# A change to a kernel

A Trainium2 kernel in raw Bass. Each change is traced through the code before it is run; then its result is given, and at the end why.

## The kernel

This version passes the check below. Lines that stand in the diff are not repeated here, as marked.

~~~python
from contextlib import ExitStack
import concourse.bass as bass
from concourse import mybir
F32 = mybir.dt.float32
F32R = mybir.dt.float32r
I32 = mybir.dt.int32
ALU = mybir.AluOpType
ACT = mybir.ActivationFunctionType
AX_X = mybir.AxisListType.X
P = 128
# ... lines 11 to 16 stand in the diff
    DFF = w1.shape[1]
    NK = D // P
    NJ = S // P
    NT = B * NJ
    NF = DFF // P
    TOP = S // 8
    SLOTS = B * TOP
    PER_EXPERT = VOCAB // E
    assert (NK, NJ, SLOTS) == (2, 2, P)
    x_tiles = x.rearrange("b (j p) d -> p (b j) d", p=P)
    out_tiles = out.rearrange("b (j p) d -> p (b j) d", p=P)
    wT_tiles = wT.rearrange("e (k p) r -> e p k r", p=P)
    w1_tiles = w1.rearrange("(k p) f -> p k f", p=P)
    w2_tiles = w2.rearrange("(f p) d -> p f d", p=P)
    with ExitStack() as ctx:
        def sb(name, shape, dt=F32):
            return ctx.enter_context(nc.sbuf_tensor(name, shape, dt))
        def psum(name, shape):
            return ctx.enter_context(nc.psum_tensor(name, shape, F32))
        def sem(name):
            return ctx.enter_context(nc.semaphore(name))
        x_in = sb("x_in", [P, NT, D])
        tok = sb("tok", [P, NT], I32)
        wT_in = sb("wT_in", [P, E, NK, D])
        w1_in = sb("w1_in", [P, NK, DFF])
        w2_in = sb("w2_in", [P, NF, D])
        wr_all = sb("wr_all", [P, D])
        br_all = sb("br_all", [P, 1])
# ... lines 45 to 51 stand in the diff
        minus_half = sb("minus_half", [P, NT])
        at_least = sb("at_least", [P, E + 1, NT])
        mask = sb("mask", [P, E, NT])
        w_hi = sb("w_hi", [P, E, NK, D], F32R)
        w_lo = sb("w_lo", [P, E, NK, D], F32R)
        stats = sb("stats", [P, NT, 6])
# ... lines 58 to 63 stand in the diff
        silu = sb("silu", [P, 2, NK, S])
        gu = sb("gu", [P, E, NK, S])
        gu_hi = sb("gu_hi", [P, E, NK, S], F32R)
        gu_lo = sb("gu_lo", [P, E, NK, S], F32R)
        x1 = sb("x1", [P, NT, D])
        stats2 = sb("stats2", [P, NJ, 6])
# ... lines 70 to 109 stand in the diff
        d_wr = sem("d_wr")
        d_b = sem("d_b")
        d_w1 = sem("d_w1")
        d_w2 = sem("d_w2")
        d_out = sem("d_out")
        s_iota = sem("s_iota")
        s_const = sem("s_const")
        s_half = sem("s_half")
        s_geq = sem("s_geq")
        s_mask = sem("s_mask")
        s_whi = sem("s_whi")
        s_wlo = [sem(f"s_wlo{e}") for e in range(E)]
        s_stats = sem("s_stats")
        s_mean = sem("s_mean")
        s_veps = sem("s_veps")
        s_rstd = sem("s_rstd")
        s_xn = sem("s_xn")
        s_xTps = sem("s_xTps")
        s_xhi = sem("s_xhi")
        s_xlo = sem("s_xlo")
        s_h = sem("s_h")
        s_silu = sem("s_silu")
        s_gu = sem("s_gu")
        s_ghi = sem("s_ghi")
        s_glo = sem("s_glo")
        s_y = sem("s_y")
        s_x1 = sem("s_x1")
        s_stats2 = sem("s_stats2")
        s_mean2 = sem("s_mean2")
        s_veps2 = sem("s_veps2")
        s_rstd2 = sem("s_rstd2")
        s_xn2 = sem("s_xn2")
        s_base = sem("s_base")
        s_logit = sem("s_logit")
# ... lines 144 to 152 stand in the diff
        s_gather = sem("s_gather")
# ... lines 154 to 162 stand in the diff
        s_g = sem("s_g")
        s_ffn = sem("s_ffn")
# ... lines 165 to 171 stand in the diff
        block = ctx.enter_context(nc.Block())
        @block.sync
        def _(sp):
            sp.dma_start(x_in[:, 0:NJ, :], x_tiles[:, 0:NJ, :]).then_inc(d_x[0], 16)
            sp.dma_start(wT_in[:, 1], wT_tiles[1]).then_inc(d_wT[1], 16)
            sp.dma_start(tok[:, :], tokens).then_inc(d_tok, 16)
            sp.dma_start(x_in[:, NJ:2 * NJ, :], x_tiles[:, NJ:2 * NJ, :]).then_inc(d_x[1], 16)
            sp.dma_start(wT_in[:, 3], wT_tiles[3]).then_inc(d_wT[3], 16)
            sp.dma_start(br_all[:, :], br.partition_broadcast(P)).then_inc(d_wr, 16)
            sp.dma_start(wr_all[:, :], wr.partition_broadcast(P)).then_inc(d_wr, 16)
            for b in range(2, B):
                sp.dma_start(x_in[:, NJ * b:NJ * b + NJ, :], x_tiles[:, NJ * b:NJ * b + NJ, :]).then_inc(d_x[b], 16)
            sp.dma_start(b1_cols[:, :], b1).then_inc(d_b, 16)
            sp.dma_start(b2_row[:, :], b2).then_inc(d_b, 16)
# ... lines 186 to 192 stand in the diff
        def _(pe):
            def transpose_xn(b):
                pe.wait_ge(s_xn, b + 1)
                wait(pe, s_xlo, b)
                for k in range(NK):
                    for j in range(NJ):
                        mm = pe.transpose(xT_ps[:, k, P * j:P * j + P], xn[:, j, P * k:P * k + P], ident[:, :])
                mm.then_inc(s_xTps, 1)
            def layer1(b, e):
                u = E * b + e
                pe.wait_ge(s_xlo, b + 1)
                if isinstance(b, int) and b == 0:
                    pe.wait_ge(s_wlo[e], 1)
                wait(pe, s_gu, u - 1)
                for f in range(NK):
                    rows = slice(P * f, P * f + P)
                    n = 0
                    for k in range(NK):
                        for w, v in ((w_hi, xT_hi), (w_hi, xT_lo), (w_lo, xT_hi)):
                            mm = pe.matmul(h_ps[e % 2][:, f, :], w[:, e, k, rows], v[:, b, k, :],
                                           start=(n == 0), stop=(n == 3 * NK - 1))
                            n += 1
                mm.then_inc(s_h, 1)
            def layer2(b, e):
                u = E * b + e
                pe.wait_ge(s_glo, u + 1)
                wait(pe, s_x1, NJ * (u - 1))
                for j in range(NJ):
                    cols = slice(P * j, P * j + P)
                    n = 0
                    for k in range(NK):
                        for g, w in ((gu_hi, w_hi), (gu_hi, w_lo), (gu_lo, w_hi)):
                            mm = pe.matmul(y_ps[e % 2][:, j, :], g[:, e, k, cols], w[:, e, k, :],
                                           start=(n == 0), stop=(n == 3 * NK - 1))
# ... lines 227 to 249 stand in the diff
                if not last:
                    transpose_xn(b + 1)
                layer1(b, 3)
                layer2(b, 1)
                if not last:
                    layer1(b + 1, 0)
                if not first:
                    logit_row(b - 1)
                layer2(b, 2)
# ... lines 259 to 266 stand in the diff
            layer1(0, 1)
            pe.wait_ge(s_const, 3)
            batch(0, first=True)
# ... lines 270 to 308 stand in the diff
            act.dma_start(wT_in[:, 2], wT_tiles[2]).then_inc(d_wT[2], 16)
            act.preload_act_table(ACT.Silu)
            def split_w(e):
                act.wait_ge(d_wT[e], 16)
                act.activation(w_hi[:, e], wT_in[:, e], ACT.Copy).then_inc(s_whi, 1)
# ... lines 314 to 372 stand in the diff
            pool.memset(minus_half[:, :], -0.5).then_inc(s_half, 1)
            def inverse_root(variance, shifted_var, target, shifted_signal, signal, count):
                pool.tensor_scalar(shifted_var, variance, EPS, None, ALU.add).then_inc(shifted_signal, 1)
                pool.wait_ge(shifted_signal, count)
                pool.tensor_tensor(target, shifted_var, minus_half[:, 0:target.shape[1]], ALU.pow).then_inc(signal, 1)
            def rstd_x(tiles, count):
                pool.wait_ge(s_mean, count)
                inverse_root(mean_var[:, tiles, 1], var_eps[:, tiles], rstd[:, tiles], s_veps, s_rstd, count)
            def rstd_x1(b):
                pool.wait_ge(s_mean2, b + 1)
                wait(pool, s_xn2, b)
                inverse_root(mean_var2[:, :, 1], var_eps2[:, :], rstd2[:, :], s_veps2, s_rstd2, b + 1)
            def split_w(e):
                pool.wait_ge(s_whi, e + 1)
                pool.tensor_tensor(w_lo[:, e], wT_in[:, e], w_hi[:, e].bitcast(F32), ALU.subtract).then_inc(s_wlo[e], 1)
            def low_part(b, e):
                u = E * b + e
                pool.wait_ge(s_ghi, u + 1)
                pool.tensor_tensor(gu_lo[:, e], gu[:, e], gu_hi[:, e].bitcast(F32),
# ... lines 392 to 398 stand in the diff
                    rstd_x1(b - 1)
                low_part(b, 2)
                low_part(b, 3)
                if not first:
                    add_base(b - 1)
                if not last:
                    low_part(b + 1, 0)
                    low_part(b + 1, 1)
            pool.wait_ge(s_half, 1)
            rstd_x(slice(0, NJ), 1)
# ... lines 409 to 415 stand in the diff
            for b in range(1, B - 1):
                batch(b)
            batch(B - 1, last=True)
            rstd_x1(B - 1)
            add_base(B - 1)
        @block.vector
        def _(dve):
            def statistics(source, st, mv, tiles, signal_st, count, signal):
                for j, t in enumerate(tiles):
                    dve.bn_stats(st[:, j, :], source[:, t, :]).then_inc(signal_st, 1)
                dve.wait_ge(signal_st, count)
                for j, t in enumerate(tiles):
                    aggr = dve.bn_aggr(mv[:, j, :], st[:, j, :])
                aggr.then_inc(signal, 1)
            def stats_x1(b):
                wait(dve, s_mean2, b)
                wait(dve, s_xn2, b)
                wait(dve, s_veps2, b)
# ... lines 434 to 441 stand in the diff
                                          ALU.subtract, ALU.mult)
# ... lines 443 to 462 stand in the diff
            def gate(b, e):
                u = E * b + e
                dve.wait_ge(s_silu, u + 1)
                wait(dve, s_glo, u - E + 1)
                dve.tensor_tensor(gu[:, e], silu[:, e % 2], h_ps[e % 2][:, :, :], ALU.mult).then_inc(s_gu, 1)
            def accumulate(b, e):
                u = E * b + e
                dve.wait_ge(s_y, u + 1)
                for j in range(NJ):
                    t = NJ * b + j
                    if e > 0:
                        dve.wait_ge(s_x1, NJ * (u - 1) + j + 1)
# ... lines 475 to 534 stand in the diff
            dve.tensor_scalar(ident[:, :], col_minus_row[:, 0:P], 0.0, None, ALU.is_equal).then_inc(s_const, 1)
            split_w(1)
            normalise_x(0)
            dve.memset(at_least[:, 0, :], 1.0).then_inc(s_geq, 1)
            dve.memset(at_least[:, E, :], 0.0).then_inc(s_geq, 1)
            dve.wait_ge(d_tok, 16)
            for e in range(1, E):
                dve.tensor_scalar(at_least[:, e, :], tok[:, :], float(e * PER_EXPERT), None,
                                  ALU.is_ge).then_inc(s_geq, 1)
            split_x(0)
            dve.wait_ge(s_geq, E + 1)
            dve.tensor_tensor(mask[:, :, :], at_least[:, 0:E, :], at_least[:, 1:E + 1, :],
                              ALU.subtract).then_inc(s_mask, 1)
            for b in range(1, B):
# ... lines 549 to 563 stand in the diff
            batch(B - 1, last=True)
# ... lines 565 to 601 stand in the diff
    from concourse.bass_utils import run_bass_kernel_spmd
    B, S, D = x.shape
    flat = np.ascontiguousarray
    arrays = {
        "x": flat(x),
        "tokens": flat(np.asarray(itok_BxS_13_99985).reshape(-1, P).T),
        "wT": flat(np.asarray(ctx_2048).transpose(0, 2, 1)),
        "wr": flat(np.asarray(L0_ffn_Wr).reshape(D)),
        "br": flat(L0_ffn_br),
        "w1": flat(L0_ffn_W1),
        "b1": flat(np.asarray(L0_ffn_b1).reshape(-1, P).T),
        "w2": flat(L0_ffn_W2),
        "b2": flat(np.asarray(L0_ffn_b2).reshape(1, D)),
    }
    nc = bacc.Bacc("TRN2", target_bir_lowering=False, num_devices=1)
    args = [nc.dram_tensor(f"in_{n}", a.shape, mybir.dt.from_np(a.dtype), kind="ExternalInput").ap()
            for n, a in arrays.items()]
    args.append(nc.dram_tensor("out", (B, S, D), F32, kind="ExternalOutput").ap())
    fused_layers(nc, *args)
    r = run_bass_kernel_spmd(nc, [{f"in_{n}": a for n, a in arrays.items()}], core_ids=[0])
    return r.results[0]["out"]
~~~

## The check

Each version is built for the chip and then run in the instruction-level simulator with its race detector on. The run must end, and the outputs must be finite and agree with the reference within bounds. A version can fail by a data race, a semaphore race, a deadlock, NaN or inf, wrong values, a read of memory that it has not written, or a refusal by the build. The simulator fills memory that was never written with NaN and refuses most reads of bytes that still belong to an earlier tile. The race detector takes semaphore waits and drains, with what follows from them, as order. Queue order serves between TensorE's matmuls and transposes, except in the row-tile case below; on another engine it does not order a compute instruction's write after an earlier compute instruction's read, whatever the distance. It also counts as data races, when nothing orders them, two engines on one PSUM bank and 32-partition quadrant, reads included; two matmuls from different row tiles of one tiling mode into one bank and quadrant; and two Pool instructions in which different Q7 cores both read or both write the same 16 partitions, the cores being counted from each operand's start partition. A wait on an engine's compute instruction covers its earlier compute instructions. Most reads of SBUF or PSUM bytes last written under another tensor's name are refused, padding included.

## Change 1, to the kernel above

~~~diff
--- before.py
+++ after.py
@@ -11,6 +11,8 @@
 VOCAB = 12500
 EPS = 1e-5
 NOT_CHOSEN = 1000.0
+WARM_START = 30
+WARM_RANK = 14
 def fused_layers(nc, x, tokens, wT, wr, br, w1, b1, w2, b2, out):
     B, S, D = x.shape
     E = wT.shape[0]
@@ -45,7 +47,10 @@
         b1_cols = sb("b1_cols", [P, NF])
         b2_row = sb("b2_row", [1, D])
         col_minus_row = sb("col_minus_row", [P, S], I32)
-        slot_of_batch = sb("slot_of_batch", [P, B, SLOTS], I32)
+        slot_iota = sb("slot_iota", [P, B, SLOTS], I32)
+        slot_of_batch = sb("slot_of_batch", [P, B, SLOTS])
+        same_batch = sb("same_batch", [P, SLOTS])
+        warm = sb("warm", [P, 2 * S], mybir.dt.bfloat16)
         ident = sb("ident", [P, P])
         earlier = sb("earlier", [P, NJ, S])
         ones = sb("ones", [P, P])
@@ -58,6 +63,7 @@
         mean_var = sb("mean_var", [P, NT, 2])
         var_eps = sb("var_eps", [P, NT])
         rstd = sb("rstd", [P, NT])
+        minus_mean = sb("minus_mean", [P, NT])
         xn = sb("xn", [P, NJ, D])
         xT_hi = sb("xT_hi", [P, B, NK, S], F32R)
         xT_lo = sb("xT_lo", [P, B, NK, S], F32R)
@@ -70,40 +76,38 @@
         mean_var2 = sb("mean_var2", [P, NJ, 2])
         var_eps2 = sb("var_eps2", [P, NJ])
         rstd2 = sb("rstd2", [P, NJ])
-        xn2 = sb("xn2", [P, NJ, D])
+        xn2 = sb("xn2", [P, NT, D])
         base = sb("base", [P, NT, D])
         product = sb("product", [P, NJ, D])
         logits = sb("logits", [P, NT])
         diag = sb("diag", [P, NJ, P])
-        above = sb("above", [P, NJ])
-        tied = sb("tied", [P, NJ])
+        above = sb("above", [P, NT])
+        tied = sb("tied", [P, NT])
         scratch_above = sb("scratch_above", [P, NJ, S])
         scratch_tied = sb("scratch_tied", [P, NJ, S])
-        rank = sb("rank", [P, NT])
-        slot_rank = sb("slot_rank", [P, NJ])
-        select = sb("select", [P, NJ, SLOTS])
+        select = sb("select", [P, NT, SLOTS])
         selectT = sb("selectT", [P, NT, P], F32R)
         top_logit = sb("top_logit", [P, B])
         shifted = sb("shifted", [P, NT])
-        expo = sb("expo", [P, NT])
-        expo_top = sb("expo_top", [P, NT])
-        expo_sum = sb("expo_sum", [P, B])
-        expo_inv = sb("expo_inv", [P, B])
-        weight = sb("weight", [P, NT])
+        expo = sb("expo", [P, 1])
+        expo_inv = sb("expo_inv", [P, 1])
+        weight = sb("weight", [P, 1])
         fxT = sb("fxT", [P, NK, SLOTS])
         gT = sb("gT", [P, NF, SLOTS])
-        ffn = sb("ffn", [P, D])
         ffn_hi = sb("ffn_hi", [P, D], F32R)
         ffn_lo = sb("ffn_lo", [P, D], F32R)
         result = sb("result", [P, NT, D])
         h_ps = [psum(f"h_ps{i}", [P, NK, S]) for i in range(2)]
         y_ps = [psum(f"y_ps{i}", [P, NJ, D]) for i in range(2)]
         xT_ps = psum("xT_ps", [P, NK, S])
-        logit_ps = psum("logit_ps", [P, S])
-        fxT_ps = psum("fxT_ps", [P, 2 * NK, SLOTS])
+        logit_ps = psum("logit_ps", [P, 2 * S])
+        fx_ps = psum("fx_ps", [P, 2 * S])
+        fxT_ps = fx_ps[:, 0:NK * SLOTS].rearrange("p (k s) -> p k s", k=NK)
+        shift_ps = xT_ps[:, 0, 0:1]
         selT_ps = psum("selT_ps", [P, 4, P])
-        ffn_ps = logit_ps
-        sum_ps = xT_ps[:, 0, 0:NT]
+        ffn_ps = logit_ps[:, 0:D]
+        sum_ps = logit_ps[:, D:D + 1]
+        out_ps = [h_ps[0], h_ps[1], y_ps[0], y_ps[1]]
         d_x = [sem(f"d_x{b}") for b in range(B)]
         d_tok = sem("d_tok")
         d_wT = [sem(f"d_wT{e}") for e in range(E)]
@@ -144,9 +148,7 @@
         s_diag = sem("s_diag")
         s_lrow = sem("s_lrow")
         s_count = sem("s_count")
-        s_rank = sem("s_rank")
         s_top = sem("s_top")
-        s_srank = sem("s_srank")
         s_select = sem("s_select")
         s_selT = sem("s_selT")
         s_selTsb = sem("s_selTsb")
@@ -154,9 +156,7 @@
         s_fx = sem("s_fx")
         s_shift = sem("s_shift")
         s_exp = sem("s_exp")
-        s_etop = sem("s_etop")
         s_sum = sem("s_sum")
-        s_esum = sem("s_esum")
         s_einv = sem("s_einv")
         s_weight = sem("s_weight")
         s_hid = sem("s_hid")
@@ -165,7 +165,15 @@
         s_fhi = sem("s_fhi")
         s_flo = sem("s_flo")
         s_add = sem("s_add")
+        s_warm = sem("s_warm")
+        s_slots = sem("s_slots")
+        s_same = sem("s_same")
+        s_same0 = sem("s_same0")
+        s_mmean = sem("s_mmean")
+        s_gathered = sem("s_gathered")
+        s_shifted = sem("s_shifted")
         s_res = sem("s_res")
+        s_res_act = sem("s_res_act")
         def wait(eng, semaphore, value):
             if not isinstance(value, int) or value > 0:
                 eng.wait_ge(semaphore, value)
@@ -186,7 +194,7 @@
             sp.dma_start(w1_in[:, :, :], w1_tiles).then_inc(d_w1, 16)
             sp.dma_start(w2_in[:, :, :], w2_tiles).then_inc(d_w2, 16)
             for b in range(B):
-                sp.wait_ge(s_res, NJ * b + NJ)
+                sp.wait_ge((s_res, s_res_act)[b % 2], b // 2 + 1)
                 sp.dma_start(out_tiles[:, NJ * b:NJ * b + NJ, :], result[:, NJ * b:NJ * b + NJ, :]).then_inc(d_out, 16)
             sp.wait_ge(d_out, 16 * B)
         @block.tensor
@@ -227,23 +235,38 @@
                             n += 1
                 mm.then_inc(s_y, 1)
             def logit_row(b):
-                pe.wait_ge(s_diag, b + 1)
+                pe.wait_ge(s_diag, NJ * (b + 1))
                 wait(pe, s_top, b)
                 for j in range(NJ):
                     mm = pe.matmul(logit_ps[:, P * j:P * j + P], ones[:, :], diag[:, j, :], start=True, stop=True)
                 mm.then_inc(s_lrow, 1)
             def gather(b):
                 pe.wait_ge(s_select, b + 1)
-                wait(pe, s_selTsb, b)
-                for j in range(NJ):
-                    mm = pe.transpose(selT_ps[:, j, :], select[:, j, :], ident[:, :])
-                mm.then_inc(s_selT, 1)
                 for k in range(NK):
                     for j in range(NJ):
-                        first = isinstance(b, int) and b == 0 and (k, j) == (0, 0)
-                        mm = pe.matmul(fxT_ps[:, k, :], xn2[:, j, P * k:P * k + P], select[:, j, :],
-                                       start=first, stop=False, skip_group_check=True)
+                        t = NJ * b + j
+                        mm = pe.matmul(fxT_ps[:, k, :], xn2[:, t, P * k:P * k + P], select[:, t, :],
+                                       start=(b == 0 and k == 0 and j == 0), stop=False, skip_group_check=True)
                 mm.then_inc(s_gather, 1)
+                pe.wait_ge(s_shift, b + 1)
+                for j in range(NJ):
+                    t = NJ * b + j
+                    mm = pe.matmul(shift_ps, select[:, t, :], shifted[:, t:t + 1], start=(b == 0 and j == 0), stop=False,
+                                   skip_group_check=True)
+                mm.then_inc(s_shifted, 1)
+            def transpose_select(b):
+                wait(pe, s_selTsb, b)
+                for j in range(NJ):
+                    mm = pe.transpose(selT_ps[:, j, :], select[:, NJ * b + j, :], ident[:, :])
+                mm.then_inc(s_selT, 1)
+            def put_base(b):
+                pe.wait_ge(s_base, b + 1)
+                for j in range(NJ):
+                    pe.matmul(out_ps[b][:, j, :], ident[:, :], base[:, NJ * b + j, :], start=(j == 0), stop=False,
+                              skip_group_check=True)
+            def keep_warm(n, bank):
+                for _ in range(n):
+                    pe.matmul(bank[:, :, :], warm[:, 0:P], warm[:, :], start=True, stop=True)
             def batch(b, first=False, last=False):
                 layer1(b, 2)
                 layer2(b, 0)
@@ -259,8 +282,8 @@
                 if not last:
                     layer1(b + 1, 1)
                 layer2(b, 3)
-                if not first:
-                    gather(b - 1)
+            pe.wait_ge(s_warm, 1)
+            keep_warm(WARM_START, xT_ps)
             pe.wait_ge(s_const, 1)
             transpose_xn(0)
             layer1(0, 0)
@@ -270,39 +293,58 @@
             for b in range(1, B - 1):
                 batch(b)
             batch(B - 1, last=True)
+            for b in range(B - 1):
+                gather(b)
+                transpose_select(b)
+            pe.wait_ge(s_x1, NJ * E * B)
+            for b in range(B - 1):
+                put_base(b)
             logit_row(B - 1)
+            put_base(B - 1)
+            pe.wait_ge(s_selTsb, B - 1)
+            keep_warm(WARM_RANK, selT_ps)
             gather(B - 1)
-            hid = [t[:, i, :] for t in (h_ps[0], h_ps[1], y_ps[0], y_ps[1]) for i in range(1)]
+            transpose_select(B - 1)
+            hid = (fx_ps[:, 0:SLOTS], selT_ps[:, 0, :], xT_ps[:, 0, 0:SLOTS])
             pe.wait_ge(s_fx, 1)
             pe.wait_ge(d_w1, 16)
             pe.wait_ge(d_w2, 16)
             pe.wait_ge(d_b, 32)
-            pe.wait_ge(s_top, B)
-            pe.matmul(ffn_ps[:, :], ones[0:1, :], b2_row[:, :], start=True, stop=False)
+            def ffn_in(f):
+                for k in range(NK):
+                    mm = pe.matmul(hid[f % 3], w1_in[:, k, P * f:P * f + P], fxT[:, k, :],
+                                   start=(k == 0), stop=(k == NK - 1))
+                mm.then_inc(s_hid, 1)
             def ffn_out(f):
                 pe.wait_ge(s_g, f + 1)
-                return pe.matmul(ffn_ps[:, :], gT[:, f, :], w2_in[:, f, :], start=False, stop=(f == NF - 1))
-            for f in range(NF):
-                wait(pe, s_g, f - 3)
-                for k in range(NK):
-                    mm = pe.matmul(hid[f % 4][:, 0:SLOTS], w1_in[:, k, P * f:P * f + P], fxT[:, k, :],
-                                   start=(k == 0), stop=(k == NK - 1))
-                mm.then_inc(s_hid, 1)
-                if f >= 2:
-                    ffn_out(f - 2)
-            ffn_out(NF - 2)
-            ffn_out(NF - 1).then_inc(s_ffn, 1)
-            pe.wait_ge(s_etop, 1)
-            pe.matmul(sum_ps, ones[:, :], expo_top[:, :], start=True, stop=True).then_inc(s_sum, 1)
+                return pe.matmul(ffn_ps, gT[:, f, :], w2_in[:, f, :], start=False, stop=(f == NF - 1))
+            ffn_in(0)
+            pe.wait_ge(s_exp, 1)
+            pe.wait_ge(s_same, 1)
+            pe.wait_ge(s_top, B)
+            pe.matmul(sum_ps, same_batch[:, :], expo[:, :], start=True, stop=True).then_inc(s_sum, 1)
             pe.wait_ge(s_selTsb, B)
+            ffn_in(1)
+            ffn_in(2)
+            pe.wait_ge(s_einv, 1)
+            pe.matmul(ffn_ps, ones[0:1, :], b2_row[:, :], start=True, stop=False)
+            for f in range(3, NF):
+                ffn_out(f - 3)
+                ffn_in(f)
+            for f in range(NF - 3, NF):
+                mm = ffn_out(f)
+            mm.then_inc(s_ffn, 1)
             pe.wait_ge(s_fhi, 1)
-            for t in range(NT):
-                bank = (h_ps[0], h_ps[1], y_ps[0], y_ps[1])[t // 2]
-                pe.matmul(bank[:, t % 2, :], selectT[:, t, :], ffn_hi[:, :], start=True, stop=False)
-                pe.wait_ge(s_flo, 1)
-                mm = pe.matmul(bank[:, t % 2, :], selectT[:, t, :], ffn_lo[:, :], start=False, stop=True)
-                if t % 2:
-                    mm.then_inc(s_add, 1)
+            for b in range(B):
+                for j in range(NJ):
+                    pe.matmul(out_ps[b][:, j, :], selectT[:, NJ * b + j, :], ffn_hi[:, :], start=False, stop=False,
+                              skip_group_check=True)
+                if b == 0:
+                    pe.wait_ge(s_flo, 1)
+                for j in range(NJ):
+                    mm = pe.matmul(out_ps[b][:, j, :], selectT[:, NJ * b + j, :], ffn_lo[:, :], start=False, stop=True,
+                                   skip_group_check=True)
+                mm.then_inc(s_add, 1)
         @block.scalar
         def _(act):
             act.dma_start(wT_in[:, 0], wT_tiles[0]).then_inc(d_wT[0], 16)
@@ -314,59 +356,81 @@
             def split_x(b):
                 act.wait_ge(s_xTps, b + 1)
                 act.activation(xT_hi[:, b], xT_ps[:, :, :], ACT.Copy).then_inc(s_xhi, 1)
-            def unit(b, e):
+            def normalise_x(b):
+                act.wait_ge(s_mmean, 1)
+                act.wait_ge(s_xTps, b)
+                for j in range(NJ):
+                    t = NJ * b + j
+                    n = act.activation(xn[:, j, :], x_in[:, t, :], ACT.Identity, bias=minus_mean[:, t:t + 1],
+                                       scale=rstd[:, t:t + 1])
+                n.then_inc(s_xn, 1)
+            def gate(b, e):
                 u = E * b + e
                 act.wait_ge(s_h, u + 1)
                 wait(act, s_gu, u - 1)
                 act.activation(silu[:, e % 2], h_ps[e % 2][:, :, :], ACT.Silu).then_inc(s_silu, 1)
-                act.wait_ge(s_gu, u + 1)
+            def high_part(b, e):
+                act.wait_ge(s_gu, E * b + e + 1)
                 act.activation(gu_hi[:, e], gu[:, e], ACT.Copy).then_inc(s_ghi, 1)
             def diagonal(b):
-                act.wait_ge(s_logit, b + 1)
                 wait(act, s_lrow, b)
                 for j in range(NJ):
                     t = NJ * b + j
-                    d = act.activation(diag[:, j, :], ident[:, :], ACT.Copy, scale=logits[:, t:t + 1])
-                d.then_inc(s_diag, 1)
+                    act.wait_ge(s_logit, t + 1)
+                    act.activation(diag[:, j, :], ident[:, :], ACT.Copy, scale=logits[:, t:t + 1]).then_inc(s_diag, 1)
             def keep_selectT(b):
                 act.wait_ge(s_selT, b + 1)
                 act.activation(selectT[:, NJ * b:NJ * b + NJ, :], selT_ps[:, 0:NJ, :], ACT.Copy).then_inc(s_selTsb, 1)
             def batch(b, first=False, last=False):
-                unit(b, 2)
+                gate(b, 2)
+                high_part(b, 2)
                 if not last:
                     split_x(b + 1)
-                unit(b, 3)
+                gate(b, 3)
                 if not first:
                     diagonal(b - 1)
-                if not last:
-                    unit(b + 1, 0)
-                    unit(b + 1, 1)
-                if not first:
-                    keep_selectT(b - 1)
+                high_part(b, 3)
+                if not last:
+                    gate(b + 1, 0)
+                    high_part(b + 1, 0)
+                    gate(b + 1, 1)
+                    high_part(b + 1, 1)
             split_w(0)
             split_w(1)
             split_x(0)
             split_w(2)
             split_w(3)
-            unit(0, 0)
-            unit(0, 1)
+            gate(0, 0)
+            normalise_x(1)
+            high_part(0, 0)
+            gate(0, 1)
+            high_part(0, 1)
             batch(0, first=True)
+            normalise_x(2)
             for b in range(1, B - 1):
                 batch(b)
+                if b < B - 2:
+                    normalise_x(b + 2)
             batch(B - 1, last=True)
             act.preload_act_table(ACT.Exp)
+            for b in range(B - 1):
+                keep_selectT(b)
             diagonal(B - 1)
-            act.wait_ge(s_shift, 1)
-            act.activation(expo[:, :], shifted[:, :], ACT.Exp).then_inc(s_exp, 1)
+            act.wait_ge(s_shifted, B)
+            act.activation(expo[:, :], shift_ps, ACT.Exp).then_inc(s_exp, 1)
             act.preload_act_table(ACT.Gelu)
             keep_selectT(B - 1)
-            hid = [t[:, 0, :] for t in (h_ps[0], h_ps[1], y_ps[0], y_ps[1])]
+            hid = (fx_ps[:, 0:SLOTS], selT_ps[:, 0, :], xT_ps[:, 0, 0:SLOTS])
             act.wait_ge(d_b, 32)
             for f in range(NF):
                 act.wait_ge(s_hid, f + 1)
-                act.activation(gT[:, f, :], hid[f % 4][:, 0:SLOTS], ACT.Gelu, bias=b1_cols[:, f:f + 1]).then_inc(s_g, 1)
+                act.activation(gT[:, f, :], hid[f % 3], ACT.Gelu, bias=b1_cols[:, f:f + 1]).then_inc(s_g, 1)
             act.wait_ge(s_ffn, 1)
-            act.activation(ffn_hi[:, :], ffn_ps[:, :], ACT.Copy).then_inc(s_fhi, 1)
+            act.wait_ge(s_weight, 1)
+            act.activation(ffn_hi[:, :], ffn_ps, ACT.Copy, scale=weight[:, 0:1]).then_inc(s_fhi, 1)
+            for b in range(1, B, 2):
+                act.wait_ge(s_add, b + 1)
+                act.activation(result[:, NJ * b:NJ * b + NJ, :], out_ps[b][:, :, :], ACT.Copy).then_inc(s_res_act, 1)
         @block.gpsimd
         def _(pool):
             pool.iota(col_minus_row[:, :], [[1, S]], base=0, channel_multiplier=-1).then_inc(s_iota, 1)
@@ -392,7 +456,8 @@
                                    ALU.subtract).then_inc(s_glo, 1)
             def add_base(b):
                 pool.wait_ge(s_xn2, b + 1)
-                pool.tensor_tensor(base[:, NJ * b:NJ * b + NJ, :], x1[:, NJ * b:NJ * b + NJ, :], xn2[:, :, :],
+                pool.tensor_tensor(base[:, NJ * b:NJ * b + NJ, :], x1[:, NJ * b:NJ * b + NJ, :],
+                                   xn2[:, NJ * b:NJ * b + NJ, :],
                                    ALU.add).then_inc(s_base, 1)
             def batch(b, first=False, last=False):
                 if not first:
@@ -409,7 +474,7 @@
             split_w(0)
             split_w(2)
             rstd_x(slice(NJ, NT), 2)
-            pool.iota(slot_of_batch[:, :, :], [[-TOP, B], [1, SLOTS]], base=0, channel_multiplier=0).then_inc(s_iota, 1)
+            pool.iota(slot_iota[:, :, :], [[-TOP, B], [1, SLOTS]], base=0, channel_multiplier=0).then_inc(s_iota, 1)
             low_part(0, 0)
             low_part(0, 1)
             batch(0, first=True)
@@ -434,8 +499,7 @@
                 dve.wait_ge(s_x1, NJ * E * (b + 1))
                 statistics(x1, stats2, mean_var2, [NJ * b + j for j in range(NJ)], s_stats2, NJ * b + NJ, s_mean2)
             def normalise_x(b):
-                dve.wait_ge(s_rstd, 1 if isinstance(b, int) and b == 0 else 2)
-                wait(dve, s_xTps, b)
+                dve.wait_ge(s_rstd, 1)
                 for j in range(NJ):
                     t = NJ * b + j
                     n = dve.tensor_scalar(xn[:, j, :], x_in[:, t, :], mean_var[:, t, 0:1], rstd[:, t:t + 1],
@@ -443,20 +507,18 @@
                 n.then_inc(s_xn, 1)
             def normalise_x1(b):
                 dve.wait_ge(s_rstd2, b + 1)
-                wait(dve, s_gather, b)
-                wait(dve, s_base, b)
-                for j in range(NJ):
-                    n = dve.tensor_scalar(xn2[:, j, :], x1[:, NJ * b + j, :], mean_var2[:, j, 0:1], rstd2[:, j:j + 1],
+                for j in range(NJ):
+                    t = NJ * b + j
+                    n = dve.tensor_scalar(xn2[:, t, :], x1[:, t, :], mean_var2[:, j, 0:1], rstd2[:, j:j + 1],
                                           ALU.subtract, ALU.mult)
                 n.then_inc(s_xn2, 1)
             def router(b):
                 dve.wait_ge(s_xn2, b + 1)
-                wait(dve, s_logit, b)
-                for j in range(NJ):
-                    t = NJ * b + j
-                    r = dve.tensor_tensor_reduce(product[:, j, :], xn2[:, j, :], wr_all[:, :], 1.0, br_all[:, 0:1],
-                                                 ALU.mult, ALU.add, logits[:, t:t + 1])
-                r.then_inc(s_logit, 1)
+                wait(dve, s_logit, NJ * b)
+                for j in range(NJ):
+                    t = NJ * b + j
+                    dve.tensor_tensor_reduce(product[:, j, :], xn2[:, t, :], wr_all[:, :], 1.0, br_all[:, 0:1],
+                                             ALU.mult, ALU.add, logits[:, t:t + 1]).then_inc(s_logit, 1)
             def split_x(b):
                 dve.wait_ge(s_xhi, b + 1)
                 dve.tensor_tensor(xT_lo[:, b], xT_ps[:, :, :], xT_hi[:, b].bitcast(F32), ALU.subtract).then_inc(s_xlo, 1)
@@ -475,60 +537,53 @@
                     dve.scalar_tensor_tensor(out=x1[:, t, :], in0=y_ps[e % 2][:, j, :], scalar=mask[:, e, t:t + 1],
                                              in1=(x_in if e == 0 else x1)[:, t, :], op0=ALU.mult,
                                              op1=ALU.add).then_inc(s_x1, 1)
-            def ranks(b):
+            def choose(b):
                 dve.wait_ge(s_lrow, b + 1)
-                wait(dve, s_rank, b)
-                for j in range(NJ):
-                    t = NJ * b + j
-                    dve.tensor_scalar(scratch_above[:, j, :], logit_ps[:, :], logits[:, t:t + 1], 0.0, ALU.is_gt,
-                                      ALU.add, accum_out=above[:, j:j + 1]).then_inc(s_count, 1)
-                    dve.scalar_tensor_tensor(out=scratch_tied[:, j, :], in0=logit_ps[:, :], scalar=logits[:, t:t + 1],
-                                             in1=earlier[:, j, :], op0=ALU.is_equal, op1=ALU.mult,
-                                             accum_out=tied[:, j:j + 1]).then_inc(s_count, 1)
-                dve.reduce_max(top_logit[:, b:b + 1], logit_ps[:, :], AX_X).then_inc(s_top, 1)
+                wait(dve, s_count, 2 * NJ * b)
+                for j in range(NJ):
+                    t = NJ * b + j
+                    n = P * (j + 1)
+                    dve.tensor_scalar(scratch_above[:, j, :], logit_ps[:, 0:S], logits[:, t:t + 1], 0.0, ALU.is_gt,
+                                      ALU.add, accum_out=above[:, t:t + 1]).then_inc(s_count, 1)
+                    dve.scalar_tensor_tensor(out=scratch_tied[:, j, 0:n], in0=logit_ps[:, 0:n],
+                                             scalar=logits[:, t:t + 1], in1=earlier[:, j, 0:n], op0=ALU.is_equal,
+                                             op1=ALU.mult, accum_out=tied[:, t:t + 1]).then_inc(s_count, 1)
                 dve.wait_ge(s_count, 2 * NJ * (b + 1))
-                dve.tensor_tensor(rank[:, NJ * b:NJ * b + NJ], above[:, :], tied[:, :], ALU.add).then_inc(s_rank, 1)
-            def choose(b):
-                dve.wait_ge(s_rank, b + 1)
-                wait(dve, s_gather, b)
-                wait(dve, s_select, b)
-                for j in range(NJ):
-                    t = NJ * b + j
-                    dve.tensor_scalar(slot_rank[:, j:j + 1], rank[:, t:t + 1], float(TOP), NOT_CHOSEN, ALU.is_ge,
-                                      ALU.mult).then_inc(s_srank, 1)
-                dve.wait_ge(s_srank, NJ * (b + 1))
-                for j in range(NJ):
-                    t = NJ * b + j
-                    s = dve.tensor_scalar(select[:, j, :], slot_of_batch[:, b, :], slot_rank[:, j:j + 1],
-                                          rank[:, t:t + 1], ALU.subtract, ALU.is_equal)
+                for j in range(NJ):
+                    t = NJ * b + j
+                    s = dve.tensor_scalar(select[:, t, :], slot_of_batch[:, b, :], above[:, t:t + 1],
+                                          tied[:, t:t + 1], ALU.subtract, ALU.is_equal)
                 s.then_inc(s_select, 1)
+                dve.reduce_max(top_logit[:, b:b + 1], logit_ps[:, 0:S], AX_X).then_inc(s_top, 1)
+                dve.wait_ge(s_top, b + 1)
+                dve.tensor_scalar(shifted[:, NJ * b:NJ * b + NJ], logits[:, NJ * b:NJ * b + NJ],
+                                  top_logit[:, b:b + 1], None, ALU.subtract).then_inc(s_shift, 1)
             def split_w(e):
                 dve.wait_ge(s_whi, e + 1)
                 dve.tensor_tensor(w_lo[:, e], wT_in[:, e], w_hi[:, e].bitcast(F32), ALU.subtract).then_inc(s_wlo[e], 1)
             def batch(b, first=False, last=False):
                 if not first:
                     stats_x1(b - 1)
-                if not last:
-                    normalise_x(b + 1)
                 gate(b, 2)
-                accumulate(b, 0)
                 if not first:
                     normalise_x1(b - 1)
                     router(b - 1)
+                accumulate(b, 0)
                 if not last:
                     split_x(b + 1)
                 gate(b, 3)
                 accumulate(b, 1)
                 if not last:
                     gate(b + 1, 0)
-                accumulate(b, 2)
-                if not first:
-                    ranks(b - 1)
-                if not last:
-                    gate(b + 1, 1)
+                    accumulate(b, 2)
                 if not first:
                     choose(b - 1)
+                if last:
+                    accumulate(b, 2)
+                if not last:
+                    gate(b + 1, 1)
                 accumulate(b, 3)
+            dve.memset(warm[:, :], 0.0).then_inc(s_warm, 1)
             dve.wait_ge(d_x[0], 16)
             statistics(x_in, stats, mean_var, range(NJ), s_stats, NJ, s_mean)
             dve.wait_ge(s_iota, 1)
@@ -549,15 +604,29 @@
                 dve.wait_ge(d_x[b], 16)
             statistics(x_in, stats[:, NJ:NT, :], mean_var[:, NJ:NT, :], range(NJ, NT), s_stats, NT, s_mean)
             split_w(3)
+            dve.wait_ge(s_rstd, 2)
+            dve.scalar_tensor_tensor(out=minus_mean[:, NJ:NT], in0=mean_var[:, NJ:NT, 0], scalar=-1.0,
+                                     in1=rstd[:, NJ:NT], op0=ALU.mult, op1=ALU.mult).then_inc(s_mmean, 1)
             gate(0, 0)
             dve.memset(ones[:, :], 1.0).then_inc(s_const, 1)
+            dve.memset(same_batch[:, :], 0.0).then_inc(s_same0, 1)
+            dve.wait_ge(s_same0, 1)
+            for b in range(B):
+                m = dve.memset(same_batch[TOP * b:TOP * b + TOP, TOP * b:TOP * b + TOP], 1.0)
+            m.then_inc(s_same, 1)
+            dve.wait_ge(s_iota, 2)
+            dve.tensor_scalar(slot_of_batch[:, :, :], slot_iota[:, :, :], float(TOP), NOT_CHOSEN, ALU.is_ge,
+                              ALU.mult).then_inc(s_slots, 1)
+            dve.wait_ge(s_slots, 1)
+            dve.tensor_tensor(slot_of_batch[:, :, :], slot_of_batch[:, :, :], slot_iota[:, :, :],
+                              ALU.add).then_inc(s_slots, 1)
             dve.tensor_scalar(earlier[:, 0, :], col_minus_row[:, :], 0.0, None, ALU.is_lt).then_inc(s_const, 1)
             dve.tensor_scalar(earlier[:, 1, :], col_minus_row[:, :], float(P), None, ALU.is_lt).then_inc(s_const, 1)
             gate(0, 1)
             dve.wait_ge(s_mask, 1)
             batch(0, first=True)
             dve.wait_ge(d_wr, 32)
-            dve.wait_ge(s_iota, 2)
+            dve.wait_ge(s_slots, 2)
             dve.wait_ge(s_const, 4)
             for b in range(1, B - 1):
                 batch(b)
@@ -565,37 +634,20 @@
             stats_x1(B - 1)
             normalise_x1(B - 1)
             router(B - 1)
-            ranks(B - 1)
             choose(B - 1)
-            dve.wait_ge(s_top, B)
-            for b in range(B):
-                v = dve.tensor_scalar(shifted[:, NJ * b:NJ * b + NJ], logits[:, NJ * b:NJ * b + NJ],
-                                      top_logit[:, b:b + 1], None, ALU.subtract)
-            v.then_inc(s_shift, 1)
             dve.wait_ge(s_gather, B)
-            dve.tensor_copy(fxT[:, :, :], fxT_ps[:, 0:NK, :]).then_inc(s_fx, 1)
-            dve.wait_ge(s_exp, 1)
-            dve.scalar_tensor_tensor(out=expo_top[:, :], in0=rank[:, :], scalar=float(TOP), in1=expo[:, :],
-                                     op0=ALU.is_lt, op1=ALU.mult).then_inc(s_etop, 1)
-            dve.wait_ge(s_ffn, 1)
+            dve.tensor_copy(fxT[:, :, :], fxT_ps).then_inc(s_fx, 1)
+            dve.wait_ge(s_sum, 1)
+            dve.reciprocal(expo_inv[:, :], sum_ps).then_inc(s_einv, 1)
+            dve.wait_ge(s_einv, 1)
+            dve.tensor_tensor(weight[:, :], expo[:, :], expo_inv[:, :], ALU.mult).then_inc(s_weight, 1)
+            dve.wait_ge(s_weight, 1)
             dve.wait_ge(s_fhi, 1)
-            dve.tensor_tensor(ffn_lo[:, :], ffn_ps[:, :], ffn_hi[:, :].bitcast(F32), ALU.subtract).then_inc(s_flo, 1)
-            dve.wait_ge(s_sum, 1)
-            dve.reduce_sum(expo_sum[:, :], sum_ps.rearrange("p (b j) -> p b j", j=NJ), AX_X).then_inc(s_esum, 1)
-            dve.wait_ge(s_esum, 1)
-            dve.reciprocal(expo_inv[:, :], expo_sum[:, :]).then_inc(s_einv, 1)
-            dve.wait_ge(s_einv, 1)
-            for b in range(B):
-                v = dve.tensor_scalar(weight[:, NJ * b:NJ * b + NJ], expo_top[:, NJ * b:NJ * b + NJ],
-                                      expo_inv[:, b:b + 1], None, ALU.mult)
-            v.then_inc(s_weight, 1)
-            dve.wait_ge(s_weight, 1)
-            dve.wait_ge(s_base, B)
-            for t in range(NT):
-                bank = (h_ps[0], h_ps[1], y_ps[0], y_ps[1])[t // 2]
-                dve.wait_ge(s_add, t // 2 + 1)
-                dve.scalar_tensor_tensor(out=result[:, t, :], in0=bank[:, t % 2, :], scalar=weight[:, t:t + 1],
-                                         in1=base[:, t, :], op0=ALU.mult, op1=ALU.add).then_inc(s_res, 1)
+            dve.scalar_tensor_tensor(out=ffn_lo[:, :], in0=ffn_ps, scalar=weight[:, 0:1],
+                                     in1=ffn_hi[:, :].bitcast(F32), op0=ALU.mult, op1=ALU.subtract).then_inc(s_flo, 1)
+            for b in range(0, B, 2):
+                dve.wait_ge(s_add, b + 1)
+                dve.tensor_copy(result[:, NJ * b:NJ * b + NJ, :], out_ps[b][:, :, :]).then_inc(s_res, 1)
 def kernel(x, itok_BxS_13_99985, ctx_2048, L0_ffn_Wr, L0_ffn_br, L0_ffn_W1, L0_ffn_b1, L0_ffn_W2, L0_ffn_b2):
     import numpy as np
     import concourse.bacc as bacc
~~~

### Trace

**1. Hunks.**
- Constants `WARM_START`, `WARM_RANK`.
- New SBUF: `slot_iota`, fp32 `slot_of_batch`, `same_batch`, `warm`, `minus_mean`. `xn2`, `select`, `above`, `tied` widen to NT; `expo`, `weight` shrink to [P,1].
- PSUM: `logit_ps` becomes [P,512]; `fx_ps`; aliases `fxT_ps`, `shift_ps`, `ffn_ps`, `sum_ps`, `out_ps`.
- Semaphores removed and added.
- SP: stores wait on `s_res` or `s_res_act`.
- PE: `s_diag` counts per tile; `gather`, `transpose_select`, `put_base`, `keep_warm`; gathers move to the tail; three `hid` banks; scatter onto `base`.
- ACT: `normalise_x`, `gate`/`high_part`, per-tile `diagonal`, per-slot Exp, scaled `ffn_hi`, odd batches of `result`.
- Pool: `add_base` index, iota target.
- DVE: `normalise_x` for batch 0 only, `ranks` merged into `choose`, new constants, new tail.

**2. Sizes.** NK=NJ=2 gives D=S=256; TOP=32, B=4, NT=8; `wT_in[:, 3]` and the batch bodies give E=4. PSUM holds `h_ps`×2, `y_ps`×2, `xT_ps`, `logit_ps`, `fx_ps`, `selT_ps`, each 512 fp32 columns: eight banks exactly. SBUF growth per partition: `xn2` +6 KiB, `select` +3, `slot_iota` +2, `warm` +1, `same_batch` +0.5, `ffn` −1, about 11.5 KiB. DFF is not given, so the total cannot be formed.

**3. `keep_warm`.** Output is 512 columns, one bank; both operands are bf16, written by the memset behind `s_warm`. The first run precedes `transpose_xn(0)` on the PE queue. The second follows `s_selTsb >= 3`, which covers the ScalarE reads of `selT_ps` for batches 0 to 2; the read for batch 3 waits `s_selT >= 4`, raised later.

**4. ScalarE `normalise_x`: who last touched `xn`?** `normalise_x(1)` waits `s_mmean >= 1` and `s_xTps >= 1`, so the batch-0 transposes, and the DVE write before them, are done. `minus_mean[:, 2:8]` is written; only t ≥ 2 is read. `rstd` comes through `s_rstd >= 2` before `s_mmean`. `normalise_x(2)` waits `s_xTps >= 2`, `normalise_x(3)` waits 3. `s_xn` now has two engines incrementing, chained through `s_xTps`: DVE gives 1, ScalarE 2, 3, 4.

**5. Start-up deadlock?** DVE raises `s_mmean` after `split_w(3)` and `s_rstd >= 2`, then runs `gate(0,0)`. ScalarE issues `gate(0,0)` before waiting on `s_mmean`, and all four `split_w` before that. Pool's `rstd_x(…,2)` follows `split_w(2)` and needs `s_mean >= 2`, raised by DVE earlier. `normalise_x(2)` follows ScalarE `batch(0)`, whose `split_x(1)` already saw `s_xTps >= 2`; PE needs `s_xn >= 3` only in `batch(1)`. No cycle forms.

**6. Batch loop order, b=1.** DVE: `stats_x1(0)`, `gate(1,2)`, `normalise_x1(0)`, `router(0)`, `accumulate(1,0)`. Pool runs `rstd_x1(0)` first. ScalarE `diagonal(0)` waits `s_logit >= 1, 2` after `gate(1,3)`. PE `logit_row(0)` follows `layer1(2,0)`, which needs `s_xlo >= 3` and `s_gu >= 7`. DVE `choose(0)` follows `accumulate(1,2)`, which needs `layer2(1,2)`, issued after `logit_row(0)`; that needs `s_glo >= 7`, from Pool's `low_part(1,2)`, which follows `high_part(1,2)`. All precede. For b=3, `choose(2)` precedes `accumulate(3,2)` and needs only `logit_row(2)`. `silu[:, e%2]` reuse keeps its `s_gu >= u-1` wait.

**7. `choose`.** `wait(dve, s_count, 4b)` orders the scratch rewrites. `s_count >= 4(b+1)` precedes the `select` writes. `logit_row(b+1)` waits `s_top >= b+1`; `reduce_max` is the last DVE reader of `logit_ps`, and the wait covers its earlier ones. Values: `slot_of_batch` is s−32b, plus 1000 where that is ≥ 32; `(slot − above) == tied` matches rank 0..31 only, since negative slots never equal a rank and 1032+ exceeds 255. `n = 128(j+1)` covers every column where `earlier` is nonzero. `earlier` and `slot_of_batch` are covered by `s_const >= 4` and `s_slots >= 2`.

**8. `gather`: `xT_ps` reuse.** `shift_ps` lies in `xT_ps`, last read by `split_x(3)`; `layer1(3,·)` waited `s_xlo >= 4` earlier on PE, and that DVE instruction waited `s_xhi`. `xn2[:, t]` precedes `router(b)`, which precedes `choose(b)` on DVE, so `s_select` covers it. `shifted` has `s_shift >= b+1`.

**9. Written bits.** The Trainium skill (PSUM — Partial Sum Buffer) states that a first matmul clears the bits of the whole bank on the written quadrants, and later ones overwrite where clear and add where set; two open groups must not both start. In `fx_ps` one start at (0,0,0), then k=1 overwrites its columns. `shift_ps` has one start at b=0, with no other PE write to `xT_ps` until `ffn_in(2)`. In `out_ps[b]`, j=0 starts, j=1 overwrites, and the scatter matmuls add; no other write reaches those four banks, as `hid` moved out. `put_base` follows `s_x1 >= 32`, the last DVE read of `y_ps`, which also follows the last `gate` reads of `h_ps`; the ScalarE Silu reads precede those through `s_silu`.

**10. `hid` banks.** `ffn_in(0)` writes `fx_ps` after `s_fx`. `ffn_in(1)` writes `selT_ps` after `s_selTsb >= 4`. `ffn_in(2)` writes `xT_ps` after `s_exp >= 1`. For f=3, `ffn_out(0)` waits `s_g >= 1` before `hid[0]` is rewritten; f=4 waits 2, and so on. Gelu of f reads a bank no running matmul targets. ScalarE reaches `keep_selectT(3)` after Exp, which needs `s_shifted >= 4` from `gather(3)`; `transpose_select(3)` follows at once.

**11. `logit_ps` tail, first part.** `sum_ps` is written after `s_top >= 4`, `s_exp`, `s_same`. DVE reads it after `s_sum`. The bias matmul into `ffn_ps` waits `s_einv`, so the reciprocal has finished. Its start clears bits only. The `same_batch` block memsets start at partitions 0, 32, 64, 96 after `s_same0`.

**12. `logit_ps` tail: do ScalarE and DVE read it together?** ScalarE reads `ffn_ps` after `s_ffn` and `s_weight`. DVE's `ffn_lo` instruction waits `s_fhi >= 1`, so the ScalarE read is complete; the dropped `s_ffn` wait follows through `s_fhi`. It has one PSUM tensor input.

**13. `ffn_lo` values.** `weight*ffn_ps − ffn_hi` is the residue of the scaled value. Scattering by `selectT` gives base + weight·ffn for chosen tokens and base otherwise. Softmax runs per 32-slot block, over logit minus batch maximum; each slot has exactly one token, so the sum is at least 1.

**14. Output.** DVE copies batches 0 and 2 after `s_add >= 1, 3`; ScalarE batches 1 and 3 after 2, 4. Banks are distinct and PE has left each bank. SP waits `s_res >= 1`, `s_res_act >= 1`, `s_res >= 2`, `s_res_act >= 2`, matching.

**15. Removed waits.** `normalise_x1` loses `s_gather` and `s_base`; `xn2` is now per tile, written once. `choose` loses `s_gather` and `s_select` for the same reason. `diag` keeps `s_lrow >= b`. `product` keeps `s_logit >= 2b`. `s_gathered` is unused. Lines 434 to 441 are not judged.

**16. Forecast.** No traced access lacks an ordering wait, the counts agree and the bit state of each bank gives the intended sums. The riskiest new accesses are `hid[2]` over `shift_ps`, closed by `pe.wait_ge(s_exp, 1)`, and the bias matmul beside `sum_ps`, closed by `pe.wait_ge(s_einv, 1)`. SBUF space stays unsummed. A pass is expected.

Verdict before the run: it passes the check (chance of passing: 66 in 100).

### Result

The version passed the check.

## Why change 1 passed

A near version failed with a data race:

~~~text
PsumBankConflict: PSUM bank conflict (core 0): Activation READ(fx_ps) and the earlier DVE READ(fx_ps) both use PSUM bank 6, partitions 0-31, and nothing orders them: the earlier instruction is DVE instruction #164 and engine Activation is only synchronized with DVE instructions through #163.
Prior Instruction I-1263 : DVE TensorCopy wait:S[s_shifted]>=4 out=[dt.float32@fxT_set:[[256, 128], [1, 256]]] in=[dt.float32@fx_ps_set:[[512, 128], [1, 256]]]  update:S[s_fx]++1
Current Instruction I-864 : ACT Activation wait:S[s_shifted]>=4 out=[dt.float32@expo_set:[[1, 128], [1, 1]]] in=[dt.float32@fx_ps_set+256:[[512, 128], [1, 1]], 0, 1, 0] func=ActivationFunctionType.Exp  update:S[s_exp]++1
~~~

From that version to this one (the hunks that bear on the fault; 2 others are left out):

~~~diff
--- before.py
+++ after.py
@@ -104,5 +104,5 @@
         fx_ps = psum("fx_ps", [P, 2 * S])
         fxT_ps = fx_ps[:, 0:NK * SLOTS].rearrange("p (k s) -> p k s", k=NK)
-        shift_ps = fx_ps[:, NK * SLOTS:NK * SLOTS + 1]
+        shift_ps = xT_ps[:, 0, 0:1]
         selT_ps = psum("selT_ps", [P, 4, P])
         ffn_ps = logit_ps[:, 0:D]
@@ -252,5 +252,5 @@
                 for j in range(NJ):
                     t = NJ * b + j
-                    mm = pe.matmul(shift_ps, select[:, t, :], shifted[:, t:t + 1], start=False, stop=False,
+                    mm = pe.matmul(shift_ps, select[:, t, :], shifted[:, t:t + 1], start=(b == 0 and j == 0), stop=False,
                                    skip_group_check=True)
                 mm.then_inc(s_shifted, 1)
@@ -265,7 +265,7 @@
                     pe.matmul(out_ps[b][:, j, :], ident[:, :], base[:, NJ * b + j, :], start=(j == 0), stop=False,
                               skip_group_check=True)
-            def keep_warm(n):
+            def keep_warm(n, bank):
                 for _ in range(n):
-                    pe.matmul(xT_ps[:, :, :], warm[:, 0:P], warm[:, :], start=True, stop=True)
+                    pe.matmul(bank[:, :, :], warm[:, 0:P], warm[:, :], start=True, stop=True)
             def batch(b, first=False, last=False):
                 layer1(b, 2)
@@ -302,8 +302,9 @@
             logit_row(B - 1)
             put_base(B - 1)
-            keep_warm(WARM_RANK)
+            pe.wait_ge(s_selTsb, B - 1)
+            keep_warm(WARM_RANK, selT_ps)
             gather(B - 1)
             transpose_select(B - 1)
-            hid = (xT_ps[:, 0, 0:SLOTS], selT_ps[:, 0, :], fx_ps[:, 0:SLOTS])
+            hid = (fx_ps[:, 0:SLOTS], selT_ps[:, 0, :], xT_ps[:, 0, 0:SLOTS])
             pe.wait_ge(s_fx, 1)
             pe.wait_ge(d_w1, 16)
@@ -636,5 +637,4 @@
             choose(B - 1)
             dve.wait_ge(s_gather, B)
-            dve.wait_ge(s_shifted, B)
             dve.tensor_copy(fxT[:, :, :], fxT_ps).then_inc(s_fx, 1)
             dve.wait_ge(s_sum, 1)
~~~

The weakest place was the new `shift_ps`. At the tail two engines read PSUM with nothing ordering them against each other: ScalarE's Exp reads `shift_ps`, and DVE's `tensor_copy(fxT[:, :, :], fxT_ps)` reads `fx_ps`. The deciding rule stands in the check and in the Trainium skill (PSUM — Partial Sum Buffer), and the message agrees with it: two engines on one bank and quadrant collide, reads against reads and disjoint columns included.

The near version had `shift_ps = fx_ps[:, NK * SLOTS:NK * SLOTS + 1]`, column 256 of the bank whose columns 0 to 255 DVE copies. I-1263 and I-864 both carried the wait `s_shifted >= 4` and neither waited on the other, so both could run together in bank 6.

Here `shift_ps = xT_ps[:, 0, 0:1]` puts the Exp read in another bank. DVE's last read of `xT_ps` is `split_x(3)`, covered through `s_xlo >= 4` on PE and then `s_shifted`.

The move needs three companions. `start=(b == 0 and j == 0)` clears the bits of the new bank. `keep_warm(WARM_RANK, selT_ps)` keeps the start-flagged warm matmuls off the open sum between `gather(2)` and `gather(3)`. The new order of `hid` puts `xT_ps` last, so that `ffn_in(2)` writes it after `pe.wait_ge(s_exp, 1)`; `ffn_in(0)` runs before that wait. DVE can also drop its `s_shifted` wait, because the shift matmuls no longer write `fx_ps` and PE next writes it only after `s_fx`. Versions lacking one companion were not run. The pass settles nothing about the chip.

The trace in hindsight. Steps 8 to 10 decided it: step 8 placed `shift_ps` in `xT_ps` behind `s_xlo >= 4`, step 9 found one start and no other PE write there until `ffn_in(2)`, and step 10 closed the `hid` reuse with `s_fx`, `s_selTsb >= 4` and `s_exp >= 1`. No step set the Exp read against the DVE copy of `fxT_ps`, the pair that failed in the near version; separate banks close it. The pass settles the SBUF space left unsummed in steps 2 and 16. Step 2 inferred E=4 from indices, step 5 took Pool's order from diff context, and step 15 left lines 434 to 441 unjudged.

To carry over. When a change packs a small result into spare columns of an existing PSUM tensor, list every engine that reads or writes that bank and check each pair for a wait, reads against reads included. After moving such an alias to another bank, recheck its start flag and any start-flagged matmul that hits that bank while the sum is open.
